# A change to a kernel

A Trainium2 kernel in Tile for eight cores. Each change is traced through the code before it is run; then its result is given, and at the end why.

## The inputs

From the reference program:

~~~python
kernel_name = 'mk_prb_d1_jaxref_r4_f2f730'
~~~

The reference program's inputs, by name, type and shape, before any split over the cores:

~~~text
L0_attn_x: bfloat16 [16, 512, 256]
L0_attn_Wq: bfloat16 [256, 256]
L0_attn_Wk: bfloat16 [256, 256]
L0_attn_Wv: bfloat16 [256, 256]
L0_attn_Wo: bfloat16 [256, 256]
L0_ffn_router_w: bfloat16 [32, 256]
L0_ffn_router_bias: bfloat16 [32]
L0_ffn_gate_w: bfloat16 [32, 128, 256]
L0_ffn_up_w: bfloat16 [32, 128, 256]
L0_ffn_down_w: bfloat16 [32, 256, 128]
L0_ffn_sgate_w: bfloat16 [512, 256]
L0_ffn_sup_w: bfloat16 [512, 256]
L0_ffn_sdown_w: bfloat16 [256, 512]
~~~

## The kernel

This version passes the check below.

~~~python
import math
from contextlib import ExitStack
from concourse import mybir, bass
from concourse.libnrt import ArmIdentity, get_dma_mask_from_physical
BF = mybir.dt.bfloat16
F32 = mybir.dt.float32
I32 = mybir.dt.int32
U32 = mybir.dt.uint32
U16 = mybir.dt.uint16
F16 = mybir.dt.float16
A = mybir.ActivationFunctionType
OP = mybir.AluOpType
AX = mybir.AxisListType
GRP = [list(range(8))]
def input_shard_spec():
    return {"L0_attn_x": (("core_a", "core_b", "hbm"), None, None)}
def kernel(tc, ins, outs):
    nc = tc.nc
    out = outs[0]
    x_d = ins["L0_attn_x"][:, :, :].rearrange("b t d -> (b t) d")
    w_d = {k: ins["L0_" + k] for k in ("attn_Wq", "attn_Wk", "attn_Wv", "attn_Wo", "ffn_router_w", "ffn_router_bias",
                                       "ffn_gate_w", "ffn_up_w", "ffn_down_w", "ffn_sgate_w", "ffn_sup_w", "ffn_sdown_w")}
    with tc.sbuf_pool(name="c", bufs=1) as cp, tc.sbuf_pool(name="w", bufs=2) as wp:
        xt = cp.tile([128, 8, 256], BF, name="xt")
        for b in range(2):
            nc.sync.dma_start(out=xt[:, 4 * b:4 * b + 4, :], in_=x_d[512 * b:512 * b + 512, :].rearrange("(j p) d -> p j d", p=128))
        def load_n(eng, name, src, c, tag=None):
            t = (wp.tile([128, c, src.shape[1]], BF, name=name, tag=tag, bufs=14) if tag else
                 cp.tile([128, c, src.shape[1]], BF, name=name))
            eng.dma_start(out=t[:], in_=src.rearrange("(c p) d -> p c d", p=128))
            return t
        rw = cp.tile([32, 256], BF, name="rw")
        nc.sync.dma_start(out=rw[:], in_=w_d["ffn_router_w"][:, :])
        rb = cp.tile([128, 32], BF, name="rb")
        nc.sync.dma_start(out=rb[:], in_=w_d["ffn_router_bias"][:].partition_broadcast(128))
        wkN = load_n(nc.scalar, "wkN", w_d["attn_Wk"][:, :], 2)
        wqN = load_n(nc.scalar, "wqN", w_d["attn_Wq"][:, :], 2)
        wvN = load_n(nc.scalar, "wvN", w_d["attn_Wv"][:, :], 2)
        dum = cp.tile([128, 1], F32, name="dum")
        nc.vector.memset(dum[:], 0.0)
        nc.scalar.activation(dum[:], dum[:], A.Sin)
        xT = wp.tile([128, 2, 1024], BF, name="xT", tag="xo", bufs=1)
        for c in range(2):
            nc.sync.dma_start_transpose(out=xT[:, c, :], in_=x_d[:, c * 128:(c + 1) * 128])
        gT = cp.tile([128, 2, 4096], BF, name="gT")
        uT = cp.tile([128, 2, 4096], BF, name="uT")
        dT = cp.tile([128, 1, 8192], BF, name="dT")
        g_d = w_d["ffn_gate_w"][:, :, :].rearrange("e h d -> (e h) d")
        u_d = w_d["ffn_up_w"][:, :, :].rearrange("e h d -> (e h) d")
        d_d = w_d["ffn_down_w"][:, :, :].rearrange("e d h -> (e d) h")
        for o in range(4):
            for (t, src) in ((gT, g_d), (uT, u_d)):
                for c in range(2):
                    nc.sync.dma_start_transpose(out=t[:, c, 1024 * o:1024 * o + 1024], in_=src[1024 * o:1024 * o + 1024, c * 128:(c + 1) * 128])
            for c in range(2):
                r = 2048 * o + 1024 * c
                nc.sync.dma_start_transpose(out=dT[:, 0, r:r + 1024], in_=d_d[r:r + 1024, :])
        sgN = load_n(nc.sync, "sgN", w_d["ffn_sgate_w"][:, :], 4, "xg")
        suN = load_n(nc.sync, "suN", w_d["ffn_sup_w"][:, :], 4, "xg")
        sdN = load_n(nc.sync, "sdN", w_d["ffn_sdown_w"][:, :], 2, "xg")
        woN = load_n(nc.sync, "woN", w_d["attn_Wo"][:, :], 2)
        z = cp.tile([128, 128], BF, name="z")
        nc.vector.memset(z[:], 0.0)
        ident = cp.tile([128, 128], BF, name="ident")
        nc.gpsimd.affine_select(out=ident[:], in_=z[:], pattern=[[-1, 128]], compare_op=OP.not_equal, fill=1.0,
                                base=0, channel_multiplier=1)
        pi = cp.tile([128, 2], I32, name="pi")
        nc.gpsimd.iota(pi[:, 0:1], pattern=[[0, 1]], base=0, channel_multiplier=1)
        ti = wp.tile([128, 512], I32, name="ti", tag="y")
        nc.gpsimd.iota(ti[:], pattern=[[1, 512]], base=0, channel_multiplier=0)
        ones = cp.tile([128, 128], BF, name="ones")
        nc.vector.memset(ones[:], 1.0)
        cmask = cp.tile([128, 128], BF, name="cmask")
        nc.gpsimd.affine_select(out=cmask[:], in_=ones[:], pattern=[[1, 128]], compare_op=OP.is_ge, fill=0.0,
                                base=0, channel_multiplier=-1)
        onh = cp.tile([128, 128], F16, name="onh")
        nc.vector.memset(onh[:], 1.0)
        tri = cp.tile([128, 128], F16, name="tri")
        nc.gpsimd.affine_select(out=tri[:], in_=onh[:], pattern=[[1, 128]], compare_op=OP.is_gt, fill=0.0,
                                base=0, channel_multiplier=-1)
        pm = cp.tile([128, 2], I32, name="pm")
        nc.vector.tensor_scalar(out=pm[:, 0:1], in0=pi[:, 0:1], scalar1=7, scalar2=None, op0=OP.bitwise_and)
        nc.vector.tensor_scalar(out=pm[:, 1:2], in0=pi[:, 0:1], scalar1=16, scalar2=None, op0=OP.bitwise_and)
        pf = cp.tile([128, 4], F32, name="pf")
        nc.vector.tensor_scalar(out=pf[:, 0:1], in0=pm[:, 0:1], scalar1=-0.125, scalar2=None, op0=OP.mult)
        nc.vector.tensor_scalar(out=pf[:, 1:2], in0=pm[:, 1:2], scalar1=-0.25 / 16, scalar2=0.25,
                                op0=OP.mult, op1=OP.add)
        nc.vector.memset(pf[:, 2:3], 10000.0)
        ve = cp.tile([128, 8], F32, name="ve")
        mh = cp.tile([128, 4], F32, name="mh")
        nc.vector.memset(mh[:], -0.5)
        nc.gpsimd.tensor_tensor(out=pf[:, 3:4], in0=pf[:, 2:3], in1=pf[:, 0:1], op=OP.pow)
        nc.vector.tensor_scalar(out=pf[:, 3:4], in0=pf[:, 3:4], scalar1=1.0 / (2 * math.pi), scalar2=None, op0=OP.mult)
        ang = wp.tile([128, 512], F32, name="ang", tag="y")
        nc.vector.tensor_scalar(out=ang[:], in0=ti[:], scalar1=pf[:, 3:4], scalar2=pf[:, 1:2], op0=OP.mult, op1=OP.add)
        cs = cp.tile([128, 512], F32, name="cs")
        nc.vector.tensor_scalar(out=cs[:], in0=ang[:], scalar1=12582912.0, scalar2=None, op0=OP.add)
        const_last = nc.vector.scalar_tensor_tensor(out=ang[:], in0=cs[:], scalar=12582912.0, in1=ang[:], op0=OP.subtract, op1=OP.subtract)
        id2i = cp.tile([128, 16], I32, name="id2i")
        nc.gpsimd.iota(id2i[:], pattern=[[256, 4], [0, 4]], base=0, channel_multiplier=2)
        id2 = cp.tile([128, 16], F16, name="id2")
        nc.vector.tensor_copy(out=id2[:], in_=id2i[:])
        iorep = cp.tile([128, 128, 16], F16, name="iorep")
        m16a = cp.tile([128, 8], F16, name="m16a")
        m16 = cp.tile([128, 8], F16, name="m16")
        s16 = cp.tile([128, 8, 16], F16, name="s16")
        s16r = cp.tile([128, 16], F32, name="s16r")
        fold = cp.tile([128, 4, 2, 16], BF, name="fold")
        i4 = ident[:].rearrange("p (a b c) -> p a b c", a=4, b=2)
        foldm = fold[:].rearrange("p a b c -> p (a b c)")
        wqE = cp.tile([128, 2, 512], BF, name="wqE")
        wkE = cp.tile([128, 2, 512], BF, name="wkE")
        wvT = cp.tile([128, 2, 256], BF, name="wvT")
        woT = cp.tile([128, 2, 256], BF, name="woT")
        sgT = cp.tile([128, 2, 512], BF, name="sgT")
        suT = cp.tile([128, 2, 512], BF, name="suT")
        sdT = cp.tile([128, 4, 256], BF, name="sdT")
        rwT = cp.tile([128, 2, 32], BF, name="rwT")
        xn = cp.tile([128, 8, 256], BF, name="xn")
        xnT = cp.tile([128, 2, 512, 2], BF, name="xnT")
        vaug = cp.tile([128, 8, 16, 17], BF, name="vaug")
        res = xn
        acc = cp.tile([128, 8, 256], F32, name="acc")
        st = cp.tile([128, 8, 6], F32, name="st")
        mv = cp.tile([128, 8, 2], F32, name="mv")
        rstd = cp.tile([128, 8], F32, name="rstd")
        nmr = cp.tile([128, 8], F32, name="nmr")
        idx = cp.tile([128, 2, 32, 8], U16, name="idx")
        swr = cp.tile([128, 32], F32, name="swr")
        rbf = cp.tile([128, 32], F32, name="rbf")
        sli = cp.tile([128, 8, 4], I32, name="sli")
        dg = cp.tile([128, 8, 128, 4], BF, name="dg")
        RL = cp.tile([128, 2, 4, 4, 4], F32, name="RL")
        with tc.psum_pool(name="pS", bufs=2) as pS, tc.psum_pool(name="pY", bufs=1) as pY, tc.psum_pool(name="pO", bufs=1) as pO, \
                tc.tile_pool(name="dr", bufs=1, space=bass.MemoryType.DRAM) as dr, ExitStack() as stk:
            gu_cm = ExitStack()
            pM = gu_cm.enter_context(tc.psum_pool(name="pM", bufs=2))
            yd = [dr.tile([4096, 256], BF, name="yd%d" % b) for b in range(2)]
            dve_last = [None]
            rts = {}
            s4s = {}
            pool_last = [None]
            def layernorm(b):
                js = slice(4 * b, 4 * b + 4)
                for j in range(4 * b, 4 * b + 4):
                    nc.vector.bn_stats(out=st[:, j, :], in_=xt[:, j, :])
                    nc.vector.bn_aggr(out=mv[:, j, :], in_=st[:, j, :])
                nc.vector.tensor_scalar(out=ve[:, js], in0=mv[:, js, 1], scalar1=1e-5, scalar2=None, op0=OP.add)
                pool_last[0] = nc.gpsimd.tensor_tensor(out=rstd[:, js], in0=ve[:, js], in1=mh[:, 0:4], op=OP.pow)
                nc.vector.scalar_tensor_tensor(out=nmr[:, js], in0=mv[:, js, 0], scalar=-1.0, in1=rstd[:, js], op0=OP.mult, op1=OP.mult)
            def PP(b):
                return pY
            def TG(b):
                return "y"
            def normalize(b):
                for j in range(4 * b, 4 * b + 4):
                    (nc.gpsimd if b else nc.vector).tensor_scalar(out=xn[:, j, :], in0=xt[:, j, :], scalar1=rstd[:, j:j + 1], scalar2=nmr[:, j:j + 1],
                                            op0=OP.mult, op1=OP.add)
                for kt in range(2):
                    pt = (pY if b else pS).tile([128, 4, 128], BF, name="pt", tag="y" if b else "s")
                    for j in range(4):
                        nc.tensor.transpose(pt[:, j, :], xn[:, 4 * b + j, kt * 128:(kt + 1) * 128], ident[:])
                    if True:
                        nc.scalar.activation(xnT[:, b, :, kt], pt[:].rearrange("p j t -> p (j t)"), A.Copy)
            def load_router():
                pt = pY.tile([128, 2, 32], BF, name="ptr", tag="y")
                for kt in range(2):
                    nc.tensor.transpose(pt[:, kt, :], rw[:, kt * 128:(kt + 1) * 128], ident[0:32, 0:32])
                nc.vector.tensor_copy(out=rwT[:], in_=pt[:])
                ps = pY.tile([128, 32], F32, name="psr", tag="y")
                for kt in range(2):
                    nc.tensor.matmul(ps[:], lhsT=ones[:], rhs=rwT[:, kt, :], start=kt == 0, stop=kt == 1)
                nc.vector.tensor_copy(out=swr[:], in_=ps[:])
                nc.vector.tensor_copy(out=rbf[:], in_=rb[:])
            def wtrans(src, nr, nk, pool, tag):
                pt = pool.tile([128, nk, nr * 128], BF, name="ptw", tag=tag)
                for k in range(nk):
                    for r in range(nr):
                        nc.tensor.transpose(pt[:, k, r * 128:r * 128 + 128], src[:, r, k * 128:k * 128 + 128], ident[:])
                return pt
            def ext(src, dst):
                pt = wtrans(src, 2, 2, pS, "s")
                v = pt[:].rearrange("p k (h i) -> p (k h) i", h=16)
                d = dst[:].rearrange("p k (h i) -> p (k h) i", h=16)
                nc.scalar.activation(d[:, :, 0:16], v[:, :, :], A.Copy)
                nc.scalar.activation(d[:, :, 16:24], v[:, :, 8:16], A.Copy, scale=-1.0)
                nc.scalar.activation(d[:, :, 24:32], v[:, :, 0:8], A.Copy)
            def wcopy(src, dst, nr, nk, pool, tag):
                pt = wtrans(src, nr, nk, pool, tag)
                nc.scalar.activation(dst[:], pt[:], A.Copy)
            def route(b, mid=None):
                js = slice(4 * b, 4 * b + 4)
                def bj(t):
                    return t.unsqueeze(1).to_broadcast([128, 4, 32])
                def be(t):
                    return t.unsqueeze(2).to_broadcast([128, 4, 32])
                pr = PP(b).tile([128, 4, 32], F32, name="pr", tag=TG(b))
                for j in range(4):
                    for kt in range(2):
                        nc.tensor.matmul(pr[:, j, :], lhsT=xT[:, kt, (4 * b + j) * 128:(4 * b + j + 1) * 128], rhs=rwT[:, kt, :],
                                         start=kt == 0, stop=kt == 1)
                t1 = wp.tile([128, 4, 32], F32, name="t1")
                lg = wp.tile([128, 4, 32], F32, name="lg")
                nc.vector.tensor_tensor(out=t1[:], in0=bj(swr[:]), in1=be(nmr[:, js]), op=OP.mult)
                nc.vector.tensor_tensor(out=t1[:], in0=t1[:], in1=bj(rbf[:]), op=OP.add)
                nc.vector.tensor_tensor(out=lg[:], in0=pr[:], in1=be(rstd[:, js]), op=OP.mult)
                nc.vector.tensor_tensor(out=lg[:], in0=lg[:], in1=t1[:], op=OP.add)
                mx = wp.tile([128, 4], F32, name="mx")
                nc.vector.tensor_reduce(out=mx[:], in_=lg[:], axis=AX.X, op=OP.max)
                lgl = nc.vector.tensor_tensor(out=lg[:], in0=lg[:], in1=be(mx[:]), op=OP.subtract)
                ex = wp.tile([128, 4, 32], F32, name="ex")
                nc.scalar.activation(ex[:], lg[:], A.Exp)
                if mid is not None:
                    with tc.issue_after(lgl.ins):
                        mid()
                v8 = wp.tile([128, 4, 8], F32, name="v8")
                i8x = wp.tile([128, 4, 8], U32, name="i8x")
                for j in range(4):
                    nc.vector.max(out=v8[:, j, :], in_=ex[:, j, :])
                for j in range(4):
                    nc.vector.max_index(out=i8x[:, j, :], in_max=v8[:, j, :], in_values=ex[:, j, :])
                ek = wp.tile([128, 4, 4], F16, name="ek")
                nc.vector.tensor_copy(out=ek[:], in_=i8x[:, :, 0:4])
                ohe = wp.tile([128, 32, 16], F16, name="ohe")
                nc.vector.tensor_tensor(out=ohe[:], in0=iorep[:, 0:32, :],
                                        in1=ek[:].rearrange("p j k -> p (j k)").unsqueeze(1).to_broadcast([128, 32, 16]), op=OP.is_equal)
                mk2 = wp.tile([128, 32, 4, 2], F16, name="mk2")
                o4 = ohe[:].rearrange("p e (j k) -> p e j k", j=4)
                nc.vector.tensor_tensor(out=mk2[:], in0=o4[:, :, :, 0:2], in1=o4[:, :, :, 2:4], op=OP.add)
                msk = wp.tile([128, 32, 4], F16, name="msk")
                nc.vector.tensor_tensor(out=msk[:], in0=mk2[:, :, :, 0], in1=mk2[:, :, :, 1], op=OP.add)
                prk = PP(b).tile([128, 4, 32], F32, name="prk", tag=TG(b))
                for jj in range(4):
                    for j2 in range(jj + 1):
                        nc.tensor.matmul(prk[:, jj, :], lhsT=tri[:] if j2 == jj else onh[:], rhs=msk[:, :, j2],
                                         start=j2 == 0, stop=j2 == jj)
                ohid = wp.tile([128, 32, 16], F16, name="ohid")
                nc.vector.tensor_tensor(out=ohid[:], in0=ohe[:], in1=id2[:].unsqueeze(1).to_broadcast([128, 32, 16]), op=OP.mult)
                rk1 = wp.tile([128, 32, 4, 4], F16, name="rk1")
                nc.vector.tensor_tensor(out=rk1[:], in0=ohe[:].rearrange("p e (j k) -> p e j k", j=4),
                                        in1=prk[:].rearrange("p j e -> p e j").unsqueeze(3).to_broadcast([128, 32, 4, 4]), op=OP.mult)
                rk = wp.tile([128, 16], F32, name="rk")
                nc.vector.tensor_reduce(out=rk[:], in_=rk1[:].rearrange("p e j k -> p (j k) e"), axis=AX.X, op=OP.add)
                rkh = wp.tile([128, 16], F16, name="rkh")
                nc.vector.tensor_copy(out=rkh[:], in_=rk[:])
                ohc = wp.tile([128, 128, 16], F16, name="ohc", tag="hs")
                nc.vector.tensor_tensor(out=ohc[:], in0=iorep[:], in1=rkh[:].unsqueeze(1).to_broadcast([128, 128, 16]), op=OP.is_equal)
                plt = PP(b).tile([128, 32], F32, name="plt", tag=TG(b))
                for jk in range(16):
                    nc.tensor.matmul(plt[:], lhsT=ohc[:, :, jk], rhs=ohid[:, :, jk], start=jk == 0, stop=jk == 15)
                lm = wp.tile([128, 8, 32], F16, name="lm")
                nc.vector.tensor_tensor(out=lm[:], in0=plt[:].unsqueeze(1).to_broadcast([128, 8, 32]),
                                        in1=m16[:].unsqueeze(2).to_broadcast([128, 8, 32]), op=OP.mult)
                pix = PP(b).tile([128, 8, 32], F32, name="pix", tag=TG(b))
                nc.tensor.matmul(pix[:].rearrange("p a e -> p (a e)"), lhsT=s16[:].rearrange("p a c -> p (a c)"),
                                 rhs=lm[:].rearrange("p a e -> p (a e)"), start=True, stop=True)
                dve_last[0] = nc.vector.tensor_copy(out=idx[:, b].rearrange("p e a -> p a e"), in_=pix[:])
                sl = wp.tile([128, 16], F32, name="sl")
                nc.vector.scalar_tensor_tensor(out=sl[:], in0=ek[:].rearrange("p j k -> p (j k)"), scalar=128.0, in1=rk[:], op0=OP.mult, op1=OP.add)
                nc.vector.tensor_scalar(out=sli[:, js, :], in0=sl[:].rearrange("p (j k) -> p j k", j=4), scalar1=4095.0, scalar2=None, op0=OP.min)
                rts[b] = (ex, v8, msk, rk)
                return ex, v8, ek, rk
            def route_tail(b, ex, v8, ek, rk):
                js = slice(4 * b, 4 * b + 4)
                zz = wp.tile([128, 4], F32, name="zz")
                nc.vector.tensor_reduce(out=zz[:], in_=ex[:], axis=AX.X, op=OP.add)
                s4 = wp.tile([128, 4], F32, name="s4")
                nc.vector.tensor_reduce(out=s4[:], in_=v8[:, :, 0:4], axis=AX.X, op=OP.add)
                nc.vector.scalar_tensor_tensor(out=s4[:], in0=zz[:], scalar=1e-12, in1=s4[:], op0=OP.mult, op1=OP.max)
                nc.vector.reciprocal(out=s4[:], in_=s4[:])
                s4s[b] = s4
                wk = wp.tile([128, 4, 4], BF, name="wk")
                nc.vector.tensor_tensor(out=wk[:], in0=v8[:, :, 0:4], in1=s4[:].unsqueeze(2).to_broadcast([128, 4, 4]), op=OP.mult)
                for j in range(4):
                    nc.vector.tensor_tensor(out=dg[:, 4 * b + j], in0=idrep[:], in1=wk[:, j, :].unsqueeze(1).to_broadcast([128, 128, 4]), op=OP.mult)
            def vproj(b):
                pv = pS.tile([128, 4, 256], F32, name="pv", tag="s")
                for j in range(4):
                    for kt in range(2):
                        nc.tensor.matmul(pv[:, j, :], lhsT=xnT[:, b, j * 128:j * 128 + 128, kt],
                                         rhs=wvT[:, kt, :], start=kt == 0, stop=kt == 1)
                nc.scalar.activation(vaug[:, 4 * b:4 * b + 4, :, 0:16], pv[:].rearrange("p j (h i) -> p j h i", h=16), A.Copy)
            act_last = [None]
            cnt = [0]
            def swiglu(o, p, n):
                th = wp.tile([128, 256], BF, name="th", bufs=3)
                act_last[0] = nc.scalar.activation(th[:, 0:n], p[:, 0, 0:n], A.Silu)
                nc.vector.tensor_tensor(out=o, in0=th[:, 0:n], in1=p[:, 1, 0:n], op=OP.mult)
            def moe(b, fill):
                pend = []
                def down():
                    q, e2, hh, py, y = pend.pop(0)
                    for ee in range(2):
                        e = 4 * q + 2 * e2 + ee
                        nc.tensor.matmul(py[:, 2 * e2 + ee, :], lhsT=hh[:, ee * 128:ee * 128 + 128], rhs=dT[:, 0, e * 256:e * 256 + 256],
                                         start=True, stop=True)
                    if e2 == 0:
                        nc.scalar.activation(y[:, 0:2, :], py[:, 0:2, :], A.Copy)
                    else:
                        nc.vector.tensor_copy(out=y[:, 2:4, :], in_=py[:, 2:4, :])
                        nc.sync.dma_start(out=yd[b][512 * q:512 * q + 512, :].rearrange("(e c) d -> c e d", e=4), in_=y[:])
                for q in range(8):
                    xg = wp.tile([128, 512, 2], BF, name="xg", bufs=14)
                    nc.gpsimd.indirect_copy(xg[:], xnT[:, b], idx[:, b, 4 * q:4 * q + 4, :].rearrange("p e a -> p (e a)"),
                                            i_know_this_is_slow=True)
                    y = wp.tile([128, 4, 256], BF, name="y")
                    py = pS.tile([128, 4, 256], F32, name="py", tag="s")
                    for e2 in range(2):
                        p = pM.tile([128, 2, 256], F32, name="gu", tag="gu")
                        for (s, w) in ((0, gT), (1, uT)):
                            for ee in range(2):
                                e4 = 2 * e2 + ee
                                e = 4 * q + e4
                                for kt in range(2):
                                    nc.tensor.matmul(p[:, s, ee * 128:ee * 128 + 128], lhsT=w[:, kt, e * 128:e * 128 + 128],
                                                     rhs=xg[:, e4 * 128:e4 * 128 + 128, kt], start=kt == 0, stop=kt == 1)
                        hh = wp.tile([128, 256], BF, name="hh", bufs=3)
                        swiglu(hh[:], p, 256)
                        pend.append((q, e2, hh, py, y))
                        if len(pend) > 1:
                            down()
                        fill(2 * q + e2)
                down()
            qs, ks = {}, {}
            def qk(b, g, src=None):
                gs = slice(g * 128, (g + 1) * 128) if isinstance(g, int) else bass.ds(g * 128, 128)
                if src is not None:
                    pk = pY.tile([128, 512], F32, name="pk", tag="y")[:]
                    pq = pO.tile([128, 512], F32, name="pq", tag="o")[:]
                elif b == 0:
                    pk = pM.tile([128, 512], F32, name="pk", tag="gu")[:]
                    pq = pM.tile([128, 512], F32, name="pq", tag="gu")[:]
                else:
                    p = pS.tile([128, 2, 512], F32, name="pqk", tag="s")
                    pk, pq = p[:, 0, :], p[:, 1, :]
                for (p, w) in ((pk, wkE), (pq, wqE)):
                    for kt in range(2):
                        nc.tensor.matmul(p, lhsT=w[:, kt, gs], rhs=xnT[:, b, :, kt] if src is None else src[:, :, kt], start=kt == 0, stop=kt == 1)
                kc = wp.tile([128, 512], BF, name="kc")
                qs[b, str(g)] = wp.tile([128, 512], BF, name="qs", tag="qs" if src is None else "xg", bufs=4 if src is None else 14)
                ks[b, str(g)] = wp.tile([128, 512], BF, name="ks", tag="ks" if src is None else "xg", bufs=4 if src is None else 14)
                nc.vector.tensor_tensor(out=kc[:], in0=pk, in1=cs[:], op=OP.mult)
                nc.vector.tensor_tensor(out=qs[b, str(g)][:], in0=pq, in1=cs[:], op=OP.mult)
                p2 = pO.tile([128, 512], F32, name="pk2", tag="o")
                nc.tensor.matmul(p2[:], lhsT=foldm, rhs=kc[:], start=True, stop=True)
                nc.scalar.activation(ks[b, str(g)][:], p2[:], A.Copy)
                return qs[b, str(g)], ks[b, str(g)]
            Es = {}
            eo = [0, 512, 1024, 896]
            def score_steps(b, g):
                k_, q_ = ks[b, str(g)], qs[b, str(g)]
                steps = []
                def score(dst, h, j):
                    nc.tensor.matmul(dst, lhsT=k_[32 * h:32 * h + 32, 128 * j:128 * j + 128],
                                     rhs=q_[32 * h:32 * h + 32, 128 * j:512], start=True, stop=True)
                def step(js, n, hp):
                    box = []
                    def mm():
                        cnt[0] += 1
                        if b and cnt[0] % 3 == 2:
                            ps = p3.tile([128, 2, 512], F32, name="ps", tag="s3")
                        else:
                            ps = pS.tile([128, 2, 512], F32, name="ps", tag="s")
                        box.append(ps)
                        o = 0
                        for j in js:
                            for h2 in range(2):
                                score(ps[:, h2, o:o + 512 - 128 * j], 2 * hp + h2, j)
                            o += 512 - 128 * j
                    def ex():
                        if (b, g) not in Es:
                            Es[b, g] = wp.tile([128, 4, 1280], BF, name="E")
                        E = Es[b, g]
                        act_last[0] = nc.scalar.activation(E[:, 2 * hp:2 * hp + 2, eo[js[0]]:eo[js[0]] + n], box[0][:, :, 0:n], A.Exp, scale=0.25)
                    return mm, ex
                for js, n in (((0,), 512), ((1, 3), 512), ((2,), 256)):
                    for hp in range(2):
                        steps.append(step(js, n, hp))
                return steps
            def masks(b, g):
                E = Es[b, g]
                for j in range(4):
                    nc.vector.tensor_tensor(out=E[:, :, eo[j]:eo[j] + 128], in0=E[:, :, eo[j]:eo[j] + 128],
                                            in1=cmask[:].unsqueeze(1).to_broadcast([128, 4, 128]), op=OP.mult)
            def scores(b, g, steps=None, done=0):
                steps = score_steps(b, g) if steps is None else steps
                for n, (mm, ex) in enumerate(steps):
                    if n >= done:
                        mm()
                    ex()
                masks(b, g)
            def pv_group(b, g):
                E = Es[b, g]
                po = pO.tile([128, 4, 4, 17], F32, name="po", tag="o")
                for i in range(4):
                    for h in range(4):
                        for j in range(i + 1):
                            c0 = eo[j] + 128 * (i - j)
                            nc.tensor.matmul(po[:, i, h, :], lhsT=E[:, h, c0:c0 + 128],
                                             rhs=vaug[:, 4 * b + j, 4 * g + h, :], start=j == 0, stop=j == i)
                rl = RL[:, b, g]
                nc.vector.reciprocal(out=rl, in_=po[:, :, :, 16])
                nc.vector.tensor_tensor(out=osb[:, b, :, 4 * g:4 * g + 4, :], in0=po[:, :, :, 0:16],
                                        in1=rl.unsqueeze(3).to_broadcast([128, 4, 4, 16]), op=OP.mult)
            def shared_tile(b, hs, n):
                c, h = n // 2, n % 2
                p = (pO if n % 2 else pY).tile([128, 2, 256], F32, name="gus", tag="o" if n % 2 else "y")
                for (s, w) in ((0, sgT), (1, suT)):
                    for kt in range(2):
                        nc.tensor.matmul(p[:, s, :], lhsT=w[:, kt, c * 128:c * 128 + 128],
                                         rhs=xnT[:, b, h * 256:h * 256 + 256, kt], start=kt == 0, stop=kt == 1)
                swiglu(hs[:, c, h * 256:h * 256 + 256], p, 256)
            def base(b, hs, yks=None, tiles=range(4)):
                for i in tiles:
                    pc = pY.tile([128, 256], F32, name="pc", tag="y")
                    ts = slice(i * 128, i * 128 + 128)
                    mm = [(hs[:, c, ts], sdT[:, c, :]) for c in range(4)]
                    if yks is not None:
                        mm += [(dg[:, 4 * b + i, :, k], yks[i][:, k, :]) for k in range(4)]
                    for n, (l, r) in enumerate(mm):
                        nc.tensor.matmul(pc[:], lhsT=l, rhs=r, start=n == 0, stop=n == len(mm) - 1)
                    nc.vector.tensor_tensor(out=acc[:, 4 * b + i, :], in0=pc[:], in1=xt[:, 4 * b + i, :], op=OP.add)
            oTs = {}
            def out_t(b, kt):
                if kt == 0:
                    oTs[b] = wp.tile([128, 2, 512], BF, name="oT", bufs=1)
                pt = pO.tile([128, 4, 128], BF, name="pt", tag="o")
                for i in range(4):
                    nc.tensor.transpose(pt[:, i, :], osb[:, b, i, 8 * kt:8 * kt + 8, :], ident[:])
                nc.vector.tensor_copy(out=oTs[b][:, kt, :], in_=pt[:].rearrange("p j t -> p (j t)"))
            def proj(b):
                oT = oTs[b]
                for i in range(0, 4, 2):
                    pf2 = (pY if i else pO).tile([128, 2, 256], F32, name="pf2", tag="y" if i else "o")
                    for ii in range(2):
                        ts = slice((i + ii) * 128, (i + ii) * 128 + 128)
                        for kt in range(2):
                            nc.tensor.matmul(pf2[:, ii, :], lhsT=oT[:, kt, ts], rhs=woT[:, kt, :], start=kt == 0, stop=kt == 1)
                    nc.vector.tensor_tensor(out=res[:, 4 * b + i:4 * b + i + 2, :], in0=pf2[:], in1=acc[:, 4 * b + i:4 * b + i + 2, :], op=OP.add)
            def final(b):
                out_t(b, 0)
                out_t(b, 1)
                proj(b)
            def all_set(v, n):
                cn = wp.tile([128, 1], F32, name="cn")
                nc.vector.tensor_reduce(out=cn[:], in_=v, axis=AX.X, op=OP.add)
                cb = wp.tile([128, 1], BF, name="cb")
                nc.vector.tensor_copy(out=cb[:], in_=cn[:])
                pg = pY.tile([1, 1], F32, name="pg", tag="y")
                nc.tensor.matmul(pg[:], lhsT=cb[:], rhs=ones[:, 0:1], start=True, stop=True)
                ci = wp.tile([1, 1], I32, name="ci")
                nc.vector.tensor_scalar(out=ci[:], in0=pg[:], scalar1=128.0 * n - 0.5, scalar2=None, op0=OP.is_ge)
                return nc.values_load(ci[:], min_val=0, max_val=1)
            def guard(b):
                ck = wp.tile([128, 80], F32, name="ck")
                rl = RL[:, b].rearrange("p g i h -> p (g i h)")
                nc.vector.tensor_scalar(out=ck[:, 64:80], in0=rts[b][3][:], scalar1=127.5, scalar2=None, op0=OP.is_lt)
                nc.vector.tensor_scalar(out=ck[:, 0:64], in0=rl, scalar1=1e-25, scalar2=None, op0=OP.is_ge)
                nc.vector.scalar_tensor_tensor(out=ck[:, 0:64], in0=rl, scalar=1e25, in1=ck[:, 0:64], op0=OP.is_le, op1=OP.mult)
                return all_set(ck[:], 80), ck
            def fallback(b, hs, ck):
                wd = wp.tile([128, 4, 32], F32, name="wd", bufs=1)
                ex, v8, msk, rk = rts[b]
                nc.vector.tensor_tensor(out=wd[:], in0=ex[:], in1=msk[:].rearrange("p e j -> p j e"), op=OP.mult)
                nc.vector.tensor_tensor(out=wd[:], in0=wd[:], in1=s4s[b][:].unsqueeze(2).to_broadcast([128, 4, 32]), op=OP.mult)
                base(b, hs)
                with tc.If(all_set(ck[:, 0:64], 64) < 1, preferred_fallthrough_block=False):
                    kio = wp.tile([128, 512], I32, name="kio", tag="xg", bufs=14)
                    nc.gpsimd.iota(kio[:], pattern=[[1, 512]], base=0, channel_multiplier=0)
                    kif = wp.tile([128, 512], F32, name="kif", tag="xg", bufs=14)
                    nc.vector.tensor_copy(out=kif[:], in_=kio[:])
                    thi = wp.tile([128, 4], I32, name="thi", bufs=1)
                    nc.gpsimd.iota(thi[:], pattern=[[128, 4]], base=0, channel_multiplier=1)
                    thr = wp.tile([128, 4], F32, name="thr", bufs=1)
                    nc.vector.tensor_copy(out=thr[:], in_=thi[:])
                    with tc.For_i(0, 4) as g:
                        q_, k_ = qk(b, g, xnT[:, b])
                        vg = wp.tile([128, 4, 4, 17], BF, name="vg", tag="th", bufs=3)
                        nc.vector.tensor_copy(out=vg[:], in_=vaug[:, 4 * b:4 * b + 4, bass.ds(g * 4, 4), :])
                        with tc.For_i(0, 4) as i:
                            neg = wp.tile([128, 512], F32, name="neg", tag="xg", bufs=14)
                            nc.vector.tensor_scalar(out=neg[:], in0=kif[:], scalar1=thr[:, bass.ds(i, 1)], scalar2=-1e30, op0=OP.is_gt, op1=OP.mult)
                            qi = wp.tile([128, 128], BF, name="qi", tag="th", bufs=3)
                            nc.vector.tensor_copy(out=qi[:], in_=q_[:, bass.ds(i * 128, 128)])
                            og = wp.tile([128, 4, 16], BF, name="og", tag="th", bufs=3)
                            for h in range(4):
                                hs = slice(32 * h, 32 * h + 32)
                                ps = pO.tile([128, 512], F32, name="ps", tag="o")
                                nc.tensor.matmul(ps[:], lhsT=qi[hs, :], rhs=k_[hs, :], start=True, stop=True)
                                sm = wp.tile([128, 512], F32, name="sm", tag="y")
                                nc.vector.tensor_tensor(out=sm[:], in0=ps[:], in1=neg[:], op=OP.add)
                                mx = wp.tile([128, 1], F32, name="amx")
                                nc.vector.tensor_reduce(out=mx[:], in_=sm[:], axis=AX.X, op=OP.max)
                                nm = wp.tile([128, 1], F32, name="anm")
                                nc.gpsimd.tensor_scalar(out=nm[:], in0=mx[:], scalar1=-0.25, scalar2=None, op0=OP.mult)
                                P = wp.tile([128, 512], BF, name="P", tag="hh", bufs=3)
                                nc.scalar.activation(P[:], sm[:], A.Exp, bias=nm[:], scale=0.25)
                                pt = pY.tile([128, 4, 128], BF, name="pt", tag="y")
                                for j in range(4):
                                    nc.tensor.transpose(pt[:, j, :], P[:, 128 * j:128 * j + 128], ident[:])
                                PT = wp.tile([128, 4, 128], BF, name="PT", tag="hh", bufs=3)
                                nc.scalar.activation(PT[:], pt[:], A.Copy)
                                po = pO.tile([128, 17], F32, name="po", tag="o")
                                for j in range(4):
                                    nc.tensor.matmul(po[:], lhsT=PT[:, j, :], rhs=vg[:, j, h, :], start=j == 0, stop=j == 3)
                                rl = wp.tile([128, 1], F32, name="arl")
                                nc.vector.reciprocal(out=rl[:], in_=po[:, 16:17])
                                nc.scalar.activation(og[:, h, :], po[:, 0:16], A.Copy, scale=rl[:])
                            nc.vector.tensor_copy(out=osb[:, b, bass.ds(i, 1), bass.ds(g * 4, 4), :].rearrange("p i h d -> p (i h) d"), in_=og[:])
                with tc.For_i(0, 32) as e:
                    we = wp.tile([128, 4], F32, name="we")
                    nc.vector.tensor_copy(out=we[:], in_=wd[:, :, bass.ds(e, 1)].rearrange("p i e -> p (i e)"))
                    gu = wp.tile([128, 2, 2, 128], BF, name="gue", tag="xg", bufs=14)
                    nc.vector.tensor_copy(out=gu[:, 0], in_=gT[:, :, bass.ds(e * 128, 128)])
                    nc.vector.tensor_copy(out=gu[:, 1], in_=uT[:, :, bass.ds(e * 128, 128)])
                    de = wp.tile([128, 256], BF, name="de", tag="xg", bufs=14)
                    nc.vector.tensor_copy(out=de[:], in_=dT[:, 0, bass.ds(e * 256, 256)])
                    for h in range(2):
                        p = pO.tile([128, 2, 256], F32, name="gu", tag="o")
                        for s in range(2):
                            for kt in range(2):
                                nc.tensor.matmul(p[:, s, :], lhsT=gu[:, s, kt, :],
                                                 rhs=xnT[:, b, h * 256:h * 256 + 256, kt], start=kt == 0, stop=kt == 1)
                        hh = wp.tile([128, 256], BF, name="hh", tag="hh", bufs=3)
                        th = wp.tile([128, 256], BF, name="th", bufs=3)
                        nc.scalar.activation(th[:], p[:, 0, :], A.Tanh, scale=0.5)
                        sg = wp.tile([128, 256], F32, name="sg", tag="y")
                        nc.vector.scalar_tensor_tensor(out=sg[:], in0=th[:], scalar=1.0, in1=p[:, 0, :], op0=OP.add, op1=OP.mult)
                        nc.vector.scalar_tensor_tensor(out=hh[:], in0=sg[:], scalar=0.5, in1=p[:, 1, :], op0=OP.mult, op1=OP.mult)
                        for ii in range(2):
                            i = 2 * h + ii
                            py = pY.tile([128, 256], F32, name="py", tag="y")
                            nc.tensor.matmul(py[:], lhsT=hh[:, 128 * ii:128 * ii + 128], rhs=de[:], start=True, stop=True)
                            ac = acc[:, 4 * b + i, :]
                            nc.vector.scalar_tensor_tensor(out=ac, in0=py[:], scalar=we[:, i:i + 1], in1=ac, op0=OP.mult, op1=OP.add)
                final(b)
            last = [None]
            def gather(b):
                yks = []
                for i in range(4):
                    yk = wp.tile([128, 4, 256], BF, name="yk", tag="xg", bufs=14)
                    yks.append(yk)
                    for k in range(4):
                        last[0] = nc.gpsimd.indirect_dma_start(out=yk[:, k, :], out_offset=None, in_=yd[b][:, :],
                                                               in_offset=bass.IndirectOffsetOnAxis(ap=sli[:, 4 * b + i, k:k + 1], axis=0))
                return yks
            nc.scalar.activation(cs[:], ang[:], A.Sin, scale=-6.2831845)
            nc.vector.tensor_reduce(out=s16r[:], in_=ident[:].rearrange("p (a b) -> p b a", a=8), axis=AX.X, op=OP.add)
            nc.vector.tensor_copy(out=s16[:], in_=s16r[:].unsqueeze(1).to_broadcast([128, 8, 16]))
            for s in range(2):
                const_last = nc.vector.tensor_tensor(out=fold[:, :, s, :], in0=i4[:, :, 0, :], in1=i4[:, :, 1, :], op=OP.add)
            ext(wkN, wkE)
            ext(wqN, wqE)
            with tc.issue_after(const_last.ins):
                layernorm(0)
                load_router()
            rstd0 = pool_last[0]
            normalize(0)
            wcopy(wvN, wvT, 2, 2, pO, "o")
            with tc.issue_after(rstd0.ins):
                nc.gpsimd.memset(vaug[:, :, :, 16], 1.0)
                nc.gpsimd.tensor_copy(out=iorep[:], in_=ti[:, 0:128].unsqueeze(2).to_broadcast([128, 128, 16]))
                idrep = cp.tile([128, 128, 4], BF, name="idrep")
                nc.gpsimd.affine_select(out=m16a[:], in_=onh[:, 0:8], pattern=[[-16, 8]], compare_op=OP.is_ge, fill=0.0,
                                        base=0, channel_multiplier=1)
                nc.gpsimd.affine_select(out=m16[:], in_=m16a[:], pattern=[[16, 8]], compare_op=OP.is_ge, fill=0.0,
                                        base=15, channel_multiplier=-1)
            qk(0, 0)
            vproj(0)
            rt0 = route(0, lambda: layernorm(1))
            idx0 = dve_last[0]
            qk(0, 1)
            scores(0, 0)
            with tc.issue_after(idx0.ins):
                rt1 = route(1)
            osb = wp.tile([128, 2, 4, 16, 16], BF, name="osb", tag="xo", bufs=1)
            normalize(1)
            for g in range(1, 4):
                if g < 3:
                    qk(0, g + 1)
                scores(0, g)
                pv_group(0, g - 1)
            pv_group(0, 3)
            with tc.issue_after(act_last[0].ins):
                hs0 = wp.tile([128, 4, 512], BF, name="hs")
                hs1 = wp.tile([128, 4, 512], BF, name="hs")
                def fill0(u):
                    if u == 0:
                        wcopy(sgN, sgT, 4, 2, pO, "o")
                    elif u == 2:
                        wcopy(suN, suT, 4, 2, pO, "o")
                    elif 5 <= u < 13:
                        shared_tile(0, hs0, u - 5)
                    elif u == 13:
                        wcopy(sdN, sdT, 2, 4, pO, "o")
                    elif u == 15:
                        wcopy(woN, woT, 2, 2, pO, "o")
                def fill1(u):
                    if u < 8:
                        shared_tile(1, hs1, u)
                moe(0, fill0)
                moe(1, fill1)
            silu_last = act_last[0]
            gu_cm.close()
            p3 = stk.enter_context(tc.psum_pool(name="p3", bufs=1))
            yA = gather(0)
            yB = gather(1)
            tc.hold_ready_signals(GRP, behind=last[0].ins)
            nc.scalar.activation(idrep[:], ident[:].unsqueeze(2).to_broadcast([128, 128, 4]), A.Copy)
            vproj(1)
            qk(1, 0)
            qk(1, 1)
            with tc.issue_after(dve_last[0].ins):
                route_tail(0, *rt0)
                route_tail(1, *rt1)
            qk(1, 2)
            qk(1, 3)
            base(0, hs0, yA)
            final(0)
            PA = {}
            for k in range(128):
                a = ArmIdentity(k, n=128)
                PA[a.logical] = a.pa
            pid = nc.sync.partition_id()
            def send(pieces):
                for arm in tc.SwitchCoreId([mybir.EngineType.Pool]):
                    r = arm.logical % 8
                    t = PA[arm.logical - r]
                    m = get_dma_mask_from_physical(arm.pa.phys, t.phys)
                    for (d, j0, n, sem) in pieces:
                        cc.remote_dma(d[:, r], res[:, j0:j0 + n, :], remote_sem=sem, pid=t.pnc,
                                      routing_id=t.rid, dma_engine_mask=m)
                    if r == 0:
                        tot = 0
                        for s in range(8):
                            tot += bin(get_dma_mask_from_physical(PA[arm.logical + s].phys, t.phys)).count("1")
                        for (d, j0, n, sem) in pieces:
                            cc.wait_inc(sem, tot, acquire=[d])
                with tc.If(pid == 0):
                    for (d, j0, n, sem) in pieces:
                        bb, j1 = j0 // 4, j0 % 4
                        nc.sync.dma_start(out=out[:, :, :].rearrange("(r b) t d -> b r (t d)", b=2)[bb, :, 32768 * j1:32768 * (j1 + n)].rearrange("r (a f) -> r a f", a=8),
                                          in_=obuf[bb, :, j1:j1 + n].rearrange("r j p d -> r (j p d)").rearrange("r (a f) -> r a f", a=8))
            obuf = nc.dram_tensor("obuf", [2, 8, 4, 128, 256], BF)
            dA, dB = [obuf[b].rearrange("r j p d -> p r j d") for b in range(2)]
            with tc.collective(replica_groups=GRP, shared_outs=[obuf[:, :, :, :, :]], sems=5) as cc:
                with tc.issue_after(silu_last.ins):
                    scores(1, 0)
                    scores(1, 1)
                pv_group(1, 0)
                s2 = score_steps(1, 2)
                ok, ck = guard(0)
                for mm, _ in s2[0:3]:
                    mm()
                with tc.If(ok < 1, preferred_fallthrough_block=False):
                    fallback(0, hs0, ck)
                send([(dA, 0, 4, cc.sems[0])])
                scores(1, 2, s2, 3)
                pv_group(1, 1)
                scores(1, 3)
                base(1, hs1, yB, (0, 1))
                pv_group(1, 2)
                out_t(1, 0)
                base(1, hs1, yB, (2, 3))
                pv_group(1, 3)
                ok, ck = guard(1)
                out_t(1, 1)
                proj(1)
                with tc.If(ok < 1, preferred_fallthrough_block=False):
                    fallback(1, hs1, ck)
                send([(dB[:, :, i:i + 1], 4 + i, 1, cc.sems[1 + i]) for i in range(4)])
~~~

## The check

Each version is built for the chip and then run in the instruction-level simulator with its race detector on. The run must end, and the outputs must be finite and agree with the reference within bounds. A version can fail by a data race, a semaphore race, a deadlock, NaN or inf, wrong values, a read of memory that it has not written, or a refusal by the build. The simulator fills memory that was never written with NaN and refuses most reads of bytes that still belong to an earlier tile. Tile gives a tile its slot at its first write; tiles of one tag take their slots in the order in which the code first writes them, while other ready work may be reordered; a deadlock over slots is found when the kernel is built.

## Change 1, to the kernel above

~~~diff
--- before.py
+++ after.py
@@ -507,32 +507,34 @@
                                 nc.vector.reciprocal(out=rl[:], in_=po[:, 16:17])
                                 nc.scalar.activation(og[:, h, :], po[:, 0:16], A.Copy, scale=rl[:])
                             nc.vector.tensor_copy(out=osb[:, b, bass.ds(i, 1), bass.ds(g * 4, 4), :].rearrange("p i h d -> p (i h) d"), in_=og[:])
-                with tc.For_i(0, 32) as e:
-                    we = wp.tile([128, 4], F32, name="we")
-                    nc.vector.tensor_copy(out=we[:], in_=wd[:, :, bass.ds(e, 1)].rearrange("p i e -> p (i e)"))
-                    gu = wp.tile([128, 2, 2, 128], BF, name="gue", tag="xg", bufs=14)
-                    nc.vector.tensor_copy(out=gu[:, 0], in_=gT[:, :, bass.ds(e * 128, 128)])
-                    nc.vector.tensor_copy(out=gu[:, 1], in_=uT[:, :, bass.ds(e * 128, 128)])
-                    de = wp.tile([128, 256], BF, name="de", tag="xg", bufs=14)
-                    nc.vector.tensor_copy(out=de[:], in_=dT[:, 0, bass.ds(e * 256, 256)])
-                    for h in range(2):
-                        p = pO.tile([128, 2, 256], F32, name="gu", tag="o")
-                        for s in range(2):
-                            for kt in range(2):
-                                nc.tensor.matmul(p[:, s, :], lhsT=gu[:, s, kt, :],
-                                                 rhs=xnT[:, b, h * 256:h * 256 + 256, kt], start=kt == 0, stop=kt == 1)
-                        hh = wp.tile([128, 256], BF, name="hh", tag="hh", bufs=3)
-                        th = wp.tile([128, 256], BF, name="th", bufs=3)
-                        nc.scalar.activation(th[:], p[:, 0, :], A.Tanh, scale=0.5)
-                        sg = wp.tile([128, 256], F32, name="sg", tag="y")
-                        nc.vector.scalar_tensor_tensor(out=sg[:], in0=th[:], scalar=1.0, in1=p[:, 0, :], op0=OP.add, op1=OP.mult)
-                        nc.vector.scalar_tensor_tensor(out=hh[:], in0=sg[:], scalar=0.5, in1=p[:, 1, :], op0=OP.mult, op1=OP.mult)
-                        for ii in range(2):
-                            i = 2 * h + ii
-                            py = pY.tile([128, 256], F32, name="py", tag="y")
-                            nc.tensor.matmul(py[:], lhsT=hh[:, 128 * ii:128 * ii + 128], rhs=de[:], start=True, stop=True)
-                            ac = acc[:, 4 * b + i, :]
-                            nc.vector.scalar_tensor_tensor(out=ac, in0=py[:], scalar=we[:, i:i + 1], in1=ac, op0=OP.mult, op1=OP.add)
+                with tc.For_i(0, 32, 4) as e0:
+                    for u in range(4):
+                        e = e0 + u
+                        we = wp.tile([128, 4], F32, name="we")
+                        nc.vector.tensor_copy(out=we[:], in_=wd[:, :, bass.ds(e, 1)].rearrange("p i e -> p (i e)"))
+                        gu = wp.tile([128, 2, 2, 128], BF, name="gue", tag="xg", bufs=14)
+                        nc.vector.tensor_copy(out=gu[:, 0], in_=gT[:, :, bass.ds(e * 128, 128)])
+                        nc.vector.tensor_copy(out=gu[:, 1], in_=uT[:, :, bass.ds(e * 128, 128)])
+                        de = wp.tile([128, 256], BF, name="de", tag="xg", bufs=14)
+                        nc.vector.tensor_copy(out=de[:], in_=dT[:, 0, bass.ds(e * 256, 256)])
+                        for h in range(2):
+                            p = pO.tile([128, 2, 256], F32, name="gu", tag="o")
+                            for s in range(2):
+                                for kt in range(2):
+                                    nc.tensor.matmul(p[:, s, :], lhsT=gu[:, s, kt, :],
+                                                     rhs=xnT[:, b, h * 256:h * 256 + 256, kt], start=kt == 0, stop=kt == 1)
+                            hh = wp.tile([128, 256], BF, name="hh", tag="hh", bufs=3)
+                            th = wp.tile([128, 256], BF, name="th", bufs=3)
+                            nc.scalar.activation(th[:], p[:, 0, :], A.Tanh, scale=0.5)
+                            sg = wp.tile([128, 256], F32, name="sg", tag="y")
+                            nc.vector.scalar_tensor_tensor(out=sg[:], in0=th[:], scalar=1.0, in1=p[:, 0, :], op0=OP.add, op1=OP.mult)
+                            nc.vector.scalar_tensor_tensor(out=hh[:], in0=sg[:], scalar=0.5, in1=p[:, 1, :], op0=OP.mult, op1=OP.mult)
+                            for ii in range(2):
+                                i = 2 * h + ii
+                                py = pY.tile([128, 256], F32, name="py", tag="y")
+                                nc.tensor.matmul(py[:], lhsT=hh[:, 128 * ii:128 * ii + 128], rhs=de[:], start=True, stop=True)
+                                ac = acc[:, 4 * b + i, :]
+                                nc.vector.scalar_tensor_tensor(out=ac, in0=py[:], scalar=we[:, i:i + 1], in1=ac, op0=OP.mult, op1=OP.add)
                 final(b)
             last = [None]
             def gather(b):
~~~

### Trace

1. The diff has one hunk, inside `fallback(b, hs, ck)`.
 - Loop header: `with tc.For_i(0, 32) as e:` becomes `with tc.For_i(0, 32, 4) as e0:`, with a Python `for u in range(4)` and `e = e0 + u`.
 - Body: the same lines, four copies per trip. It touches `wd`, `gT`, `uT`, `dT`, `xnT`, `acc`; tags `we` (2 slots), `xg` (14), `hh` (3), `th` (3), `y` in `wp` (2), `o` in `pO` (1), `y` in `pY` (1).
 - Nothing else changes: `final(b)` keeps its indentation, after the loop.

2. Trip values. `For_i(0, 32, 4)` gives e0 = 0, 4, ..., 28, which is 8 trips. With u = 0..3 the first trip covers e = 0, 1, 2, 3; the fifth, e0 = 16, covers 16..19; the last, e0 = 28, covers 28..31. Every expert is visited once, in the old ascending order. No expert is skipped and none is added twice to `acc`.

3. Index bounds, using the true last value e = 31. `wd[:, :, bass.ds(e, 1)]` reads column 31 of 32. `gT[:, :, bass.ds(e * 128, 128)]` reads 3968..4095 of 4096, and `uT` the same. `dT[:, 0, bass.ds(e * 256, 256)]` reads 7936..8191 of 8192. All stay inside.
 A question remains: what upper bound does the builder attach to `e0`? With 28, the bound of e is 31 and the slices fit. If it took 31 regardless of the step, e would be bounded by 34 and `dT` would seem to reach 8960. The printed lines do not show that bound; the loop's values themselves never go there. This stays a residual risk and is not a finding.

4. Is `e0 + u` a legal operand for `bass.ds`? The unchanged code forms `bass.ds(g * 128, 128)`, `bass.ds(g * 4, 4)` and `bass.ds(i * 128, 128)` from loop values, so arithmetic on a loop value is already lowered. Here the form is (e0 + u) * 128, an addition and a product, which is affine. The new expressions are used only by VectorE copies, as before; `we`, `gu` and `de` are then addressed statically by TensorE and VectorE. Register use grows by a few derived values per u (e, e * 128, e * 256), at most about twelve if all are held at once. No nest deepens: this loop follows the attention loops and is not inside them.

5. Names. `u` is new in `fallback`; `fill0(u)` and `fill1(u)` have their own parameters. `i = 2 * h + ii` rebinds a Python name, as before. `hs` is rebound in the attention block to a partition slice, but `base(b, hs)` runs before that, and the expert loop does not read `hs`. `e` is read only under the new assignment. No stale value is read.

6. `xg` slots. Each trip now first-writes 4 `gue` and 4 `de` tiles, 8 in total. At `fallback(0, ...)` the tiles of `yB` (4) are still to be read by `base(1, hs1, yB, ...)`, so they hold 4 of 14 slots. `yA` was last read in `base(0, hs0, yA)`, before the fallback. At least 10 slots can be free, and 8 fit even without reuse inside the trip. For b = 1, `yB` has been read too. The attention tiles `kio`, `kif`, `qs`, `ks` and `neg` have no reader in this loop.
 Sizes: `gue` is 2 * 2 * 128 * 2 = 1024 bytes and `de` is 512, both below `xg` at 512 * 2 * 2 = 2048. No space grows.

7. `we`, two slots, four tiles per trip. For u = 2 the write of `we` needs the slot of u = 0, whose last readers are the four accumulations `scalar=we[:, i:i + 1]` of u = 0. Those need `py` of u = 0, which needs `hh` and `de` of u = 0. None of these depends on a tile of u = 2, so the wait runs backward only. No cycle.

8. `hh` and `th`, three slots, eight tiles each per trip. In order, u = 0 takes `hh` 0 and 1, u = 1 takes 2, then slot 0 again. The fourth `hh` waits for two `py` matmuls of the first, which wait only on `pY` slot turnover. `th` is released after the first `scalar_tensor_tensor`. `sg` in tag `y` (2 slots) is released after the second. `th` is written before `sg`, and `sg` before `hh`, each in its own tag, so the order of first writes matches the text order.

9. PSUM, single slots. `p` (2 * 256 * 4 = 2048 bytes, one bank) in `pO` is written by 8 matmuls, read by the Tanh and the two VectorE ops, then handed to the next h. For u = 1, h = 0 the first matmul needs the readers of u = 0, h = 1 to have finished. Those readers write `hh`, whose slot needs earlier `py` matmuls. The `py` bank in `pY` alternates matmul and accumulate: 16 tiles per trip through one slot. Could `py` wait on `p`, and `p` on that same `py`? `p` of the next half needs the readers of the preceding `p`; `py` needs an earlier `hh`. The edges all go to earlier halves, so there is no cycle.
 The bank rule of the Trainium skill (PSUM) is that two engines on one bank and quadrant at once collide. Here a bank changes owner only through a slot release, and within one tile the readers follow the writes by dependency.

10. Accumulation in `p` and `py`. The groups `p[:, 0, :]` and `p[:, 1, :]` share one bank, but group s = 0 ends (kt = 1) before group s = 1 issues its `start`. The Trainium skill (PSUM) says `first_mm` clears bits over the bank and not data, so the finished columns of s = 0 survive. The `py` matmul is a single start and stop. The unrolling puts no second open group there.

11. `acc` within a trip. u = 1 reads `acc[:, 4 * b + i, :]` that u = 0 wrote, now inside one body instead of across a back edge. Both accesses are VectorE, to the same static slice `ac`, so the dependency is seen and needs its wait. The Trainium skill (VectorE) states that the DRAIN alone does not make a same-engine read-after-write safe; Tile tracks the read-after-write on `acc` and emits that wait. The old body contained only one write per slice and trip, so this pairing is new, but its addresses are static and visible. No race.

12. Neighbours. `wd` is written before the loop and only read in it. `final(b)` reads `acc` after the loop's end barrier. Outside the fallback block, the guards, the `send` calls and the semaphore counts are untouched; the block sits in `tc.If(ok < 1, ...)` and stays one scheduled unit.

13. Weighing. No fault was found in coverage, slots, banks or dependencies. The riskiest new access is `dT[:, 0, bass.ds(e * 256, 256)]` with `e = e0 + u`: it is closed by `For_i(0, 32, 4)`, whose last e0 is 28, giving 7936..8191. The open point is the bound that the builder keeps for `e0`; a refusal there would be the first fault, if any. The forecast is a pass.

Verdict before the run: it passes the check (chance of passing: 82 in 100).

### Result

The version deadlocked.

~~~text
concourse.bass_interp.DeadlockException: Deadlock detected!
Tile kio_2092 (needed by I-2041, BassTileConditionalBlock from kernel.py::657) is waiting for a slot of tag 'xg' of pool 'w' (bufs=14); only 4 of that tag's slots are held (by yk_1685, yk_1698, yk_1711, yk_1724), but this control-flow block can't start until as many are free as its body uses.
Tile E_3094 (needed by I-3095, InstActivation from kernel.py::374) is waiting for a slot of tag 'E' (without tag= or offset=, a tile's tag is its name) of pool 'w' (bufs=2); all of that tag's slots are held by E_1931, E_3026.
Tile ps_3112 (needed by I-3113, InstMatmult from kernel.py::354) is waiting for a slot of tag 's3' of pool 'p3' (bufs=1); all of that tag's slots are held by ps_3096.
Tile ps_3106 (needed by I-3107, InstMatmult from kernel.py::354) is waiting for a slot of tag 's' of pool 'pS' (bufs=2); all of that tag's slots are held by ps_3091, ps_3100.
If the tiles on a line above must be live at the same time, raise bufs= for their tag or give some of them another tag.
Core 0, ins I-2447, BassTileSwitchBlock from kernel.py::628 deadlocked waiting for instruction I-2446, InstTensorTensor from kernel.py::439 to complete in instruction I-2447
Core 0, ins I-2447, BassTileSwitchBlock from kernel.py::628 deadlocked waiting for instruction I-2440, InstTensorTensor from kernel.py::439 to complete in instruction I-2447
Core 0, ins I-3024, BassTileConditionalBlock from kernel.py::641 deadlocked waiting for instruction I-2766, InstRemoteWaitInc from kernel.py::640 to complete in instruction I-3024
Core 0, ins I-3024, BassTileConditionalBlock from kernel.py::641 deadlocked waiting for instruction I-2741, InstRemoteWaitInc from kernel.py::640 to complete in instruction I-3024
~~~

## Trying a fix

The message says that the conditional block I-2041 cannot start: `kio_2092` needs tag `xg`, four of its 14 slots are held by `yk` tiles, and as many as the body uses must be free. The four are likely `yB`, read only after `fallback(0, ...)`, which leaves 10. The body writes `kio`, `kif`, `qs`, `ks` and `neg`, five tiles. The old expert loop added one `gue` and one `de`, 7 in all; `for u in range(4)` adds four of each, 13. Step 6 compared only 8 with 10. The `E`, `s`, `s3` and switch lines likely follow from the blocked fallback. A repair here can bring the total to 10 or less with all four copies kept. Moving `de` to tag `th` gives 9 and fits that tag's size; moving `gue` there would enlarge it.

~~~diff
--- before.py
+++ after.py
@@ -516,5 +516,5 @@
                         nc.vector.tensor_copy(out=gu[:, 0], in_=gT[:, :, bass.ds(e * 128, 128)])
                         nc.vector.tensor_copy(out=gu[:, 1], in_=uT[:, :, bass.ds(e * 128, 128)])
-                        de = wp.tile([128, 256], BF, name="de", tag="xg", bufs=14)
+                        de = wp.tile([128, 256], BF, name="de", tag="th", bufs=3)
                         nc.vector.tensor_copy(out=de[:], in_=dT[:, 0, bass.ds(e * 256, 256)])
                         for h in range(2):
~~~

The body then writes five attention tiles and four `gue` in `xg`, 9 against 10 free. Tag `th` already serves more than three tiles in this body, so its demand stays at 3, and `de` at 512 bytes is below `vg` at 544. Per copy one `de` and two `th` tiles rotate; the next `de` takes a slot whose readers come earlier, so no cycle appears. A second fault behind the blocked fallback remains possible but unlikely. Chance of passing: 88 in 100.

The patched version passed the check.

The pass confirms that `xg` demand was the fault and that 9 fits; it does not test whether 10 would. The patch cures it and keeps all four copies. The `de` copies leave the 14-slot tag and share three slots with `th`. One 2048-byte `de` tile per trip in `xg` would count 10, untested. The code and the run settle the try's two "likely" readings. The `yk` tiles of `yB` are read only by `base(1, hs1, yB, ...)`, which the code places after the block, so the four held slots are theirs. The `E`, `s`, `s3` and switch waits went away with a patch that changes only the tag and `bufs` of `de`, so they followed from the blocked fallback. The patched version was not run on a chip.

## Why change 1 failed

The message gives the rule: a control-flow block starts only when as many slots of a tag are free as its body uses. That nested parts are added follows from the two runs: the expert loop's 8 tiles alone would fit 10 free slots, while the whole body's 13 did not start and its 9 did. The wait closes because `base(1, hs1, yB, ...)`, which would free `yB`, writes `pc` in the single `y` slot of `pY`, behind the block's own `y` tiles in that tag's order. Before the change the block needed 7 of the 10 free slots.

On a chip. The build stops while the instructions are being ordered, so no program exists and nothing reaches a chip.

The trace in hindsight. Step 6 is where the trace failed. It counted the 4 `yB` slots and the 10 free correctly, then compared only the loop's 8 tiles with them. It dismissed the rest with "The attention tiles `kio`, `kif`, `qs`, `ks` and `neg` have no reader in this loop", as if slots were claimed part by part inside the If. Step 12 itself noted that the block "stays one scheduled unit", but the need of that unit was not added up.

Steps 7 to 9 looked for cycles only among the loop's own tiles, and missed that `base(1, ...)` shares `pY` tag `y` with the block. Step 9 also miscounts: each `p` is written by 4 matmuls (two values of `s`, two of `kt`), not 8. That slip has no part in the deadlock. Step 13's "No fault was found in coverage, slots" falls with step 6. Its open question about the bound of `e0` was not what stopped the build; the patched version keeps `For_i(0, 32, 4)` and `e0 + u` and passes.

To carry over. When a change adds tiles inside a Tile control-flow block, add up the tiles of each tag that are first written in the whole block, nested parts included, and compare with `bufs` minus the slots held by tiles whose last reader cannot be scheduled before the block. A reader that stands later in the code but can be scheduled first does not close the wait; here the `y` slot of `pY` kept `base(1, ...)` behind the block. A sum above `bufs` counts as `bufs`: in the kernel before the change the block writes ten `hh` tiles through three slots, and no tile that is read after the block holds one of them.
